# Reordering of ScalarE and TensorE work around the handover from the first layer to the attention layer (LayerNorm high parts, hT evacuation and split, third t chunk)

A Trainium2 kernel in raw Bass, reviewed for correctness before it was run.

## The reference

~~~python
import numpy as np
import jax
import jax.numpy as jnp
def _softmax(x, axis=-1):
    return jax.nn.softmax(x, axis=axis)
def _gelu(x):
    return jax.nn.gelu(x, approximate=True)
def _silu(x):
    return jax.nn.silu(x)
def _sigmoid(x):
    return jax.nn.sigmoid(x)
def _layernorm(x, axis=-1, eps=1e-05):
    m = jnp.mean(x, axis=axis, keepdims=True)
    v = jnp.var(x, axis=axis, keepdims=True)
    return (x - m) / jnp.sqrt(v + eps)
def _scatter_add(tgt, idx, src, axis=0):
    return tgt.at[idx].add(src)
def _segment_sum(src, seg, n):
    return jax.ops.segment_sum(src, seg, n)
kernel_name = 'mk_adj_preln_d4_adj_r2_740d5d'
def setup_inputs(seed: int=0):
    np.random.seed(seed)
    _w = jnp.asarray
    def _rec_inputs():
        import jax
        import jax.numpy as jnp
        _gk = jax.random.key(seed)
        x = -0.0005207 + 1.001 * jax.random.normal(jax.random.fold_in(_gk, 1), (1354, 256), jnp.float32)
        _a = jax.random.bernoulli(jax.random.fold_in(_gk, 2), 0.00295421, (1354, 1354))
        _a = jnp.logical_or(_a, jnp.swapaxes(_a, -1, -2))
        _a = jnp.logical_or(_a, jnp.eye(1354, dtype=bool))
        _af = _a.astype(jnp.float32)
        adj = _af
        return (x, adj)
    x, adj = _rec_inputs()
    def _L0_gnn_setup():
        import jax, jax.numpy as jnp
        import numpy as np
        N = 2048
        D = 256
        H = 4
        NEG = -10000000000.0
        ALPHA = 0.3
        key = jax.random.key(seed)
        ks = jax.random.split(key, 8)
        nodes = jax.random.normal(ks[0], (N, D), dtype=jnp.float32)
        adj = (jax.random.uniform(ks[1], (N, N)) < 0.01).astype(jnp.float32)
        adj = jnp.maximum(adj, jnp.eye(N, dtype=jnp.float32))
        s = 0.05
        W_node = jax.random.normal(ks[2], (D, D), dtype=jnp.float32) * s
        b_node = jnp.zeros((D,), dtype=jnp.float32)
        K = jax.random.normal(ks[3], (H, D, D), dtype=jnp.float32) * s
        A_self = jax.random.normal(ks[4], (H, D), dtype=jnp.float32) * s
        A_neigh = jax.random.normal(ks[5], (H, D), dtype=jnp.float32) * s
        return {'nodes': nodes, 'adj': adj, 'W_node': W_node, 'b_node': b_node, 'K': K, 'A_self': A_self, 'A_neigh': A_neigh, 'num_heads': H}
    _L0_gnn_all = _L0_gnn_setup()
    _L0_gnn_in = {k: v for k, v in _L0_gnn_all.items() if k in ('W_node', 'b_node', 'K', 'A_self', 'A_neigh')}
    del _L0_gnn_all
    def _L1_gnn_setup():
        import jax, jax.numpy as jnp
        import numpy as np
        N = 4096
        D = 256
        key = jax.random.key(seed)
        ks = jax.random.split(key, 6)
        s = 1.0 / np.sqrt(D)
        return {'x': jax.random.normal(ks[0], (N, D), jnp.float32), 'spatial_encoding': jax.random.normal(ks[1], (N, N), jnp.float32), 'edge_encoding': jax.random.normal(ks[2], (N, N), jnp.float32), 'Wq': jax.random.normal(ks[3], (D, D), jnp.float32) * s, 'bq': jnp.zeros((D,), jnp.float32), 'Wk': jax.random.normal(ks[4], (D, D), jnp.float32) * s, 'bk': jnp.zeros((D,), jnp.float32), 'Wv': jax.random.normal(ks[5], (D, D), jnp.float32) * s, 'bv': jnp.zeros((D,), jnp.float32)}
    _L1_gnn_all = _L1_gnn_setup()
    _L1_gnn_in = {k: v for k, v in _L1_gnn_all.items() if k in ('Wq', 'bq', 'Wk', 'bk', 'Wv', 'bv')}
    del _L1_gnn_all
    def _L2_gnn_setup():
        import jax, jax.numpy as jnp
        import numpy as np
        N = 5000
        IN_F = 256
        OUT_F = 256
        key = jax.random.key(seed)
        k1, k2, k3 = jax.random.split(key, 3)
        x = jax.random.normal(k1, (N, IN_F), dtype=jnp.float32)
        adj = jax.random.uniform(k2, (N, N), dtype=jnp.float32)
        stdv = 1.0 / np.sqrt(OUT_F)
        weight = jax.random.uniform(k3, (IN_F, OUT_F), dtype=jnp.float32, minval=-stdv, maxval=stdv)
        t = jnp.ones((1,), dtype=jnp.float32)
        return {'x': x, 'adj': adj, 't': t, 'weight': weight}
    _L2_gnn_all = _L2_gnn_setup()
    _L2_gnn_in = {k: v for k, v in _L2_gnn_all.items() if k in ('t', 'weight')}
    del _L2_gnn_all
    def _L3_gnn_setup():
        import jax, jax.numpy as jnp
        import numpy as np
        EPS = 1e-08
        key = jax.random.key(seed)
        k1, k2, k3, k4 = jax.random.split(key, 4)
        N, IN, OUT = (4096, 256, 256)
        x = jax.random.normal(k1, (N, IN), dtype=jnp.float32)
        adj = jax.random.uniform(k2, (N, N), dtype=jnp.float32)
        W = jax.random.normal(k3, (OUT, IN), dtype=jnp.float32) * (1.0 / np.sqrt(IN))
        b = jax.random.normal(k4, (OUT,), dtype=jnp.float32) * 0.01
        return {'x': x, 'adj': adj, 'W': W, 'b': b}
    _L3_gnn_all = _L3_gnn_setup()
    _L3_gnn_in = {k: v for k, v in _L3_gnn_all.items() if k in ('W', 'b')}
    del _L3_gnn_all
    return {'x': x, 'adj': adj, 'L0_gnn_W_node': _L0_gnn_in['W_node'], 'L0_gnn_b_node': _L0_gnn_in['b_node'], 'L0_gnn_K': _L0_gnn_in['K'], 'L0_gnn_A_self': _L0_gnn_in['A_self'], 'L0_gnn_A_neigh': _L0_gnn_in['A_neigh'], 'L1_gnn_Wq': _L1_gnn_in['Wq'], 'L1_gnn_bq': _L1_gnn_in['bq'], 'L1_gnn_Wk': _L1_gnn_in['Wk'], 'L1_gnn_bk': _L1_gnn_in['bk'], 'L1_gnn_Wv': _L1_gnn_in['Wv'], 'L1_gnn_bv': _L1_gnn_in['bv'], 'L2_gnn_t': _L2_gnn_in['t'], 'L2_gnn_weight': _L2_gnn_in['weight'], 'L3_gnn_W': _L3_gnn_in['W'], 'L3_gnn_b': _L3_gnn_in['b']}
def reference(x, adj, L0_gnn_W_node, L0_gnn_b_node, L0_gnn_K, L0_gnn_A_self, L0_gnn_A_neigh, L1_gnn_Wq, L1_gnn_bq, L1_gnn_Wk, L1_gnn_bk, L1_gnn_Wv, L1_gnn_bv, L2_gnn_t, L2_gnn_weight, L3_gnn_W, L3_gnn_b):
    import jax
    import jax.numpy as jnp
    def _L0_gnn_ref(nodes, adj, W_node, b_node, K, A_self, A_neigh, num_heads):
        import jax, jax.numpy as jnp
        import numpy as np
        N = 2048
        D = 256
        H = 4
        NEG = -10000000000.0
        ALPHA = 0.3
        x = nodes @ W_node + b_node
        feats = jnp.einsum('nd,hdf->hnf', x, K)
        s = jnp.einsum('hnf,hf->hn', feats, A_self) + jnp.einsum('hnf,hf->hn', feats, A_neigh)
        s = jnp.where(s > 0, s, ALPHA * s)
        logits = s[:, :, None] + NEG * (1.0 - adj)[None]
        attn = jax.nn.softmax(logits, axis=-1)
        out = jnp.einsum('hij,hjf->hif', attn, feats)
        out = jnp.mean(out, axis=0)
        return jax.nn.relu(out)
    def _L1_gnn_ref(x, spatial_encoding, edge_encoding, Wq, bq, Wk, bk, Wv, bv):
        import jax, jax.numpy as jnp
        import numpy as np
        N = 4096
        D = 256
        q = x @ Wq.T + bq
        k = x @ Wk.T + bk
        v = x @ Wv.T + bv
        scale = 1.0 / jnp.sqrt(jnp.asarray(q.shape[-1], q.dtype))
        a = q @ k.T * scale + spatial_encoding + edge_encoding
        attn = jax.nn.softmax(a, axis=-1)
        return attn @ v
    def _L2_gnn_ref(x, adj, t, weight):
        import jax, jax.numpy as jnp
        import numpy as np
        N = 5000
        IN_F = 256
        OUT_F = 256
        ts = t[0]
        support = x @ weight
        return (1.0 - ts) * support + ts * (adj @ support)
    def _L3_gnn_ref(x, adj, W, b):
        import jax, jax.numpy as jnp
        import numpy as np
        EPS = 1e-08
        deg = adj.sum(axis=1)
        dis = (deg + EPS) ** (-0.5)
        a_norm = dis[:, None] * adj * dis[None, :]
        h = a_norm @ x
        return h @ W.T + b
    h = jnp.maximum(_layernorm(x, axis=-1), 0.0)
    x = x + _L0_gnn_ref(h, adj, L0_gnn_W_node, L0_gnn_b_node, L0_gnn_K, L0_gnn_A_self, L0_gnn_A_neigh, 4)
    h = jnp.maximum(_layernorm(x, axis=-1), 0.0)
    x = x + _L1_gnn_ref(h, adj, adj, L1_gnn_Wq, L1_gnn_bq, L1_gnn_Wk, L1_gnn_bk, L1_gnn_Wv, L1_gnn_bv)
    h = jnp.maximum(_layernorm(x, axis=-1), 0.0)
    x = x + _L2_gnn_ref(h, adj, L2_gnn_t, L2_gnn_weight)
    h = jnp.maximum(_layernorm(x, axis=-1), 0.0)
    x = x + _L3_gnn_ref(h, adj, L3_gnn_W, L3_gnn_b)
    return x
_drawn_inputs = setup_inputs
def setup_inputs(seed=0):
    import zlib
    import numpy as np
    out = dict(_drawn_inputs(seed))
    spreads = {'L0_gnn_b_node': (0.0, 0.294),
     'L1_gnn_bq': (0.0, 0.8),
     'L1_gnn_bk': (0.0, 0.8),
     'L1_gnn_bv': (0.0, 0.1)}
    factors = {'L1_gnn_Wq': 4.541, 'L1_gnn_Wk': 4.322, 'L3_gnn_b': 8.0}
    for name, (base, spread) in spreads.items():
        noise = np.random.default_rng([zlib.crc32(name.encode()), seed]).standard_normal(out[name].shape)
        drawn = base * np.exp(spread * noise) if base else spread * noise
        out[name] = jnp.asarray(drawn.astype(out[name].dtype))
    for name, factor in factors.items():
        out[name] = (out[name] * factor).astype(out[name].dtype)
    return out
~~~

## The kernel before

This version passed the check below.

Parts that the change does not touch are left out, as marked.

~~~python
from contextlib import ExitStack
import concourse.bass as bass
from concourse import mybir
F32 = mybir.dt.float32
F16 = mybir.dt.float16
ALU = mybir.AluOpType
ACT = mybir.ActivationFunctionType
AX = mybir.AxisListType
P = 128
BANK = 512
NEG = 1.0e10
LN_EPS = 1e-5
DEG_EPS = 1e-8
H_SCALE = 1024.0
T_SCALE = 0.5
W_SCALE = 256.0
LN2_15 = 10.397207708399179
NODE_HEADS = 4
def build(nc, x_in, adj, w_node, b_node, k_heads, wq, bq, wk, wv, bv, t_in, w2, w3, b3, out):
    N, D = x_in.shape
    NB = -(-N // P)
    LAST = N - (NB - 1) * P
    DT = D // P
    CHUNKS = [(c, min(BANK, N - c)) for c in range(0, N, BANK)]
    BPC = BANK // P
    NCH = len(CHUNKS)
    S_UNIT = H_SCALE * T_SCALE * float(D) ** 0.5
    L0_TURN_Y, L0_FIN, L0_HT = 2, 3, 5
    T_STEP = BPC + L0_HT
    T_BANKS = [(2, 5)] + [(6, 7)] * (NCH - 1)
    LOADS = [(0, 5), (5, NB - 1), (NB - 1, NB)]
    RING = 4
    assert NCH == 3 and DT == 2 and LAST > 64
    def rows(b):
        return LAST if b == NB - 1 else P
# ... lines 36 to 38 left out
    with ctx:
        def sb(name, shape, dt=F32):
            return ctx.enter_context(nc.sbuf_tensor(name, shape, dt))
        def sem(name):
            return ctx.enter_context(nc.semaphore(name))
# ... lines 44 to 111 left out
        ps = ctx.enter_context(nc.psum_tensor("ps", [P, 8, BANK], F32))
        ps_flat = ps[:, :, :].rearrange("p a b -> p (a b)")
        ps16 = ps_flat.bitcast(F16)
        TRIPLES = (0, 3 * BANK)
# ... lines 116 to 195 left out
        def wait_centred(eng, n):
            if n < NB and n % 2 == 0:
                eng.wait_ge(centred0_act, n // 2 + 1)
            else:
                eng.wait_ge(centred_ready, n // 2 + 1 if n < NB else NB // 2 + n - NB + 1)
        def wait_hi(eng, n):
            if n < NB and n % 2:
                eng.wait_ge(hi0_pool, n // 2 + 1)
            else:
# ... lines 205 to 252 left out
        def _(pool):
# ... lines 254 to 329 left out
            for s in range(NB + L0_HT + 1):
                if 0 <= s - L0_FIN < NB:
                    ln_scale(NB + s - L0_FIN)
                if s == T_STEP:
                    t_hi(0)
                if 0 <= s - L0_HT and s < NB:
                    split_hT(s - L0_HT)
            def scale_adj(b):
                adj_landed(pool, NB + b)
                if b >= 2:
                    pool.wait_ge(logits_ready, NB + b - 1)
                g.tensor_scalar(adj_scaled[0:rows(b), b % 2, :], adj_rows[0:rows(b), (NB + b) % 3, :],
                                2.0, S_UNIT, ALU.mult, ALU.mult).then_inc(adj_scaled_ready, 1)
            def add_bias(layer, b, bias):
                r = rows(b)
                wait_centred(pool, layer * NB + b)
                g.tensor_tensor(x[0:r, b, :], x[0:r, b, :], bias[0:r, :], ALU.add).then_inc(xb_ready, 1)
            pool.wait_ge(w_loaded["bv"], 16)
            pool.wait_ge(x_added, NB)
            scale_adj(0)
            scale_adj(1)
            for s in range(NB + 4):
                if s < NCH - 1:
                    t_hi(s + 1)
                if 0 <= s - 4 < NB:
                    ln_scale(2 * NB + s - 4)
                if 2 <= s + 1 < NB:
                    scale_adj(s + 1)
                if s < NB:
                    add_bias(1, s, bv_all)
            for b in range(NB):
                r = rows(b)
                pool.wait_ge(deg_ready, b + 1)
                g.tensor_scalar(deg_eps[0:r, b:b + 1], deg[0:r, b:b + 1], 1.0, DEG_EPS, ALU.mult, ALU.add
                                ).then_inc(dege_ready, 1)
                pool.wait_ge(dege_ready, b + 1)
                g.tensor_tensor(dis[0:r, b:b + 1], deg_eps[0:r, b:b + 1], minus_half[0:r, 0:1], ALU.pow
                                ).then_inc(dis_ready, 1)
            pool.wait_ge(w_loaded["b3"], 16)
            for b in range(NB):
                ln_scale(3 * NB + b)
            for b in range(NB):
                add_bias(3, b, b3_all)
        @block.scalar
        def _(act):
            s_ = nc.scalar
            def ln_hi(n):
                layer, b = divmod(n, NB)
                r = rows(b)
                wait_centred(act, n)
                if layer:
                    act.wait_ge(rstd_ready, n - NB + 1)
                else:
                    act.wait_ge(rstd0_ready, load_of(b) + 1)
                if layer >= 2:
                    act.wait_ge(y_mm, NB * (layer - 1))
                s_.activation(h_parts[0:r, layer % 2, b, 0, :], centred_of(n)[0:r, :], ACT.Copy,
                              scale=rstd[0:r, n:n + 1]).then_inc(hi_ready, 1)
            def exp0(b):
                r = rows(b)
                act.wait_ge(shift_ready, b + 1)
                adj_landed(act, b)
                if b >= 2:
                    act.wait_ge(p_turned, b - 1)
                s_.activation(p_hi[0:r, b % 2, :], adj_rows[0:r, b % 3, :], ACT.Exp, bias=shift[0:r, b:b + 1],
                              scale=NEG, accum_out=den[0:r, b:b + 1]).then_inc(exp_ready, 1)
            def out_pT0(b):
                act.wait_ge(p_turned, b + 1)
                if b >= 2:
                    act.wait_ge(y_mm, b - 1)
                s_.activation(pT[:, b % 2, 0:NB * P].rearrange("p (j i) -> p j i", j=NB)[:, :, 0:rows(b)],
                              ps_turned[b % 2][:, 0:NB, 0:rows(b)], ACT.Copy).then_inc(pT_ready, 1)
            def degree(b):
                r = rows(b)
                adj_landed(act, NB + b)
                if b:
                    act.wait_ge(deg_ready, b)
                if b >= 2:
                    act.wait_ge(adj_turned, b - 1)
                s_.activation(adj16[0:r, b % 2, :], adj_rows[0:r, (NB + b) % 3, :], ACT.Copy,
                              accum_out=deg[0:r, b:b + 1]).then_inc(deg_ready, 1)
            def out_adjT(b):
                act.wait_ge(adj_turned, b + 1)
                if b == 0:
                    act.wait_ge(lo_ready, NB)
                src = ps_turned[(b + 1) % 2]
                s_.activation(adjT[:, 0:NB - 1, cols(b)], src[:, 0:NB - 1, 0:rows(b)], ACT.Copy)
                s_.activation(adjT[0:LAST, NB - 1, cols(b)], src[0:LAST, NB - 1, 0:rows(b)], ACT.Copy
                              ).then_inc(adjT_ready, 1)
            def out_y(n):
                r = rows(n % NB)
                act.wait_ge(y_mm, n + 1)
                act.wait_ge(rden_ready, n + 1)
                if n >= 2:
                    act.wait_ge(y_turned, n - 1)
                to = y_rows[0:r, n % 2, :] if n < NB else y16[0:r, n % 2, 0, :]
                s_.activation(to, ps_y[0:r, :], ACT.Copy, scale=rden[0:r, n:n + 1]
                              ).then_inc(y_ready, 1)
            def out_yT(n):
                r = rows(n % NB)
                act.wait_ge(y_turned, n + 1)
                if n >= 2:
                    act.wait_ge(fin_mm, n - 1)
                if n < NB:
                    s_.activation(yT[:, n % 2, :, 0:r], ps_yT[:, :, 0:r], ACT.Copy).then_inc(yT_ready, 1)
                else:
                    s_.activation(yT16[:, n % 2, :, 0:r], ps_yT16[:, :, 0:r], ACT.Copy).then_inc(yT_ready, 1)
            def out_hT(b):
                act.wait_ge(hT_mm, b + 1)
                s_.activation(hT32[:, :, cols(b)], ps[:, 2, 0:DT * P].rearrange("p (d r) -> p d r", d=DT)[:, :, 0:rows(b)],
                              ACT.Copy).then_inc(hT32_ready, 1)
            def hT_hi(b):
                act.wait_ge(hT32_ready, b + 1)
                s_.activation(hT[:, 0, :, cols(b)], hT32[:, :, cols(b)], ACT.Copy).then_inc(hThi_ready, 1)
            def out_t(c):
                a, w = CHUNKS[c]
                for d in range(DT):
                    act.wait_ge(t_mm, DT * c + d + 1)
                    if c:
                        act.wait_ge(tTlo_ready, c)
                    s_.activation(t32[:, d, 0:w], ps[:, T_BANKS[c][d], 0:w], ACT.Identity, bias=mb_qk[:, d:d + 1],
                                  scale=T_SCALE / (H_SCALE * W_SCALE)).then_inc(t32_ready, 1)
            def out_weight(to, bank, done, count, ready, scale=1.0):
                act.wait_ge(done, count)
                s_.activation(to, ps[:, bank, :].rearrange("p (e f) -> p e f", e=DT), ACT.Copy, scale=scale
                              ).then_inc(ready, 1)
            def out_weights(s):
                if s == 0:
                    out_weight(wn_T[:, :, :], 5, wt_mm, 1, wt_ready)
                    out_weight(cut32[1], 2, wt_mm, 2, wt_ready, W_SCALE)
                    out_weight(w_fin[:, 3], 7, wt_mm, 3, wt_ready, 1.0 / H_SCALE)
                if s == 1:
                    out_weight(cut32[0], 2, wprod_mm, 1, wprod_ready, W_SCALE)
                if s == 2:
                    out_weight(w_fin[:, 0], 5, wprod_mm, 2, wprod_ready)
                    act.wait_ge(wprod_mm, 3)
                    s_.activation(bias0[:, :], ps[:, 2, 0:D], ACT.Copy).then_inc(wprod_ready, 1)
                if s == 3:
                    act.wait_ge(wprod_mm, 4)
                    s_.activation(mb_qk[:, :], ps[:, 2, 0:DT], ACT.Copy, scale=T_SCALE).then_inc(wprod_ready, 1)
                if s == 4:
                    act.wait_ge(w_loaded["w2"], 16)
                    s_.activation(w_fin[:, 2], w_fin[:, 2], ACT.Copy, scale=1.0 / H_SCALE).then_inc(w2_ready, 1)
            def ln_centre_act(b):
                r = rows(b)
                act.wait_ge(mmean_ready, load_of(b) + 1)
                s_.activation(centred_of(b)[0:r, :], x[0:r, b, :], ACT.Relu, bias=minus_mean[0:r, b:b + 1]
                              ).then_inc(centred0_act, 1)
            for b in range(0, NB, 2):
                ln_centre_act(b)
                if b == 4:
                    ln_hi(0)
                    ln_hi(2)
                    exp0(0)
            ln_hi(4)
            ln_hi(6)
            out_pT0(0)
            exp0(1)
            ln_hi(8)
            ln_hi(10)
            for s in range(NB + L0_HT + 1):
                if s == 1:
                    out_pT0(1)
                    out_y(0)
                if 0 < s < NB - 1:
                    exp0(s + 1)
                if 1 < s < NB:
                    out_pT0(s)
                if 0 <= s - L0_TURN_Y < NB:
                    out_yT(s - L0_TURN_Y)
                if s == NB:
                    degree(0)
                if 1 <= s - 1 < NB:
                    out_y(s - 1)
                out_weights(s)
                if 0 <= s - L0_FIN < NB:
                    ln_hi(NB + s - L0_FIN)
                if s == T_STEP:
                    out_t(0)
                if 0 <= s - L0_HT < NB:
                    out_hT(s - L0_HT)
                    if s >= NB:
                        hT_hi(s - L0_HT)
                if s == NB + 1:
                    out_adjT(0)
            def exp1(b):
                r = rows(b)
                n = NB + b
                act.wait_ge(shift_ready, n + 1)
                if b >= 2:
                    act.wait_ge(p_turned, n - 1)
                    act.wait_ge(plo_ready, b - 1)
                s_.activation(p_hi[0:r, b % 2, :], logits[0:r, b % 2, :], ACT.Exp, bias=shift[0:r, n:n + 1]
                              ).then_inc(exp_ready, 1)
                s_.activation(p_f32[0:r, b % 2, :], logits[0:r, b % 2, :], ACT.Exp, bias=shift[0:r, n:n + 1],
                              accum_out=den[0:r, n:n + 1]).then_inc(exp32_ready, 1)
            for s in range(NB + 4):
                if 0 <= s - 3 < NB:
                    out_y(NB + s - 3)
                if 1 <= s - 2 < NB:
                    out_adjT(s - 2)
                if 0 <= s - 4 < NB:
                    ln_hi(2 * NB + s - 4)
                if 1 < s < NB:
                    degree(s)
                if 0 <= s - 3 < NB:
                    out_yT(NB + s - 3)
                if s < NB:
                    exp1(s)
                if s == 1:
                    degree(s)
                if s < NCH - 1:
                    out_t(s + 1)
            act.wait_ge(omt_ready, 1)
            for b in range(NB):
                act.wait_ge(hT_mm, NB + b + 1)
                s_.activation(hT32[:, :, cols(b)],
                              ps[:, 6 + b % 2, 0:DT * P].rearrange("p (d r) -> p d r", d=DT)[:, :, 0:rows(b)],
                              ACT.Copy, scale=one_minus_t[:, 0:1]
                              ).then_inc(hT32_ready, 1)
            for b in range(NB):
                ln_hi(3 * NB + b)
            for c, (a, w) in enumerate(CHUNKS):
                act.wait_ge(big_mm, NCH + c + 1)
                s_.activation(yT_all[:, 1, a:a + w], ps_big[:, 1, a:a + w], ACT.Copy).then_inc(big_out_act, 1)
        @block.vector
        def _(dve):
            v = nc.vector
            def ln_stats(n):
                layer, b = divmod(n, NB)
                r = rows(b)
                if layer == 0:
                    dve.wait_ge(x_loaded[load_of(b)], 16)
                else:
                    dve.wait_ge(x_added, n - NB + 1)
                v.bn_stats(stats[0:r, n, :], x[0:r, b, :]).then_inc(stats_ready, 1)
                if layer:
                    ln_aggr(n)
            def ln_aggr(n):
                r = rows(n % NB)
                dve.wait_ge(stats_ready, n + 1)
                v.bn_aggr(mean_var[0:r, n, :], stats[0:r, n, :]).then_inc(mv_ready, 1)
            def ln_centre(n):
                layer, b = divmod(n, NB)
                r = rows(b)
                dve.wait_ge(mv_ready, n + 1)
                if n >= NB + RING:
                    dve.wait_ge(lo_ready, n - RING + 1)
                v.tensor_scalar(centred_of(n)[0:r, :], x[0:r, b, :], mean_var[0:r, n, 0:1], 0.0,
                                ALU.subtract, ALU.max).then_inc(centred_ready, 1)
            def ln_lo(n):
                layer, b = divmod(n, NB)
                r = rows(b)
                wait_hi(dve, n)
                wait_centred(dve, n)
                if layer >= 2:
                    dve.wait_ge(y_mm, NB * (layer - 1))
                v.scalar_tensor_tensor(out=h_parts[0:r, layer % 2, b, 1, :], in0=centred_of(n)[0:r, :],
                                       scalar=rstd[0:r, n:n + 1], in1=h_parts[0:r, layer % 2, b, 0, :],
                                       op0=ALU.mult, op1=ALU.subtract).then_inc(lo_ready, 1)
            def max0(b):
                r = rows(b)
                adj_landed(dve, b)
                v.tensor_reduce(row_max[0:r, b:b + 1], adj_rows[0:r, b % 3, :], AX.X, ALU.max).then_inc(max_ready, 1)
                dve.wait_ge(max_ready, b + 1)
                v.tensor_scalar(shift[0:r, b:b + 1], row_max[0:r, b:b + 1], -NEG, None, ALU.mult
                                ).then_inc(shift_ready, 1)
            def out_pT(n):
                b = n % NB
                to = pT[:, n % 2, :].rearrange("p (k j i) -> p k j i", k=2, i=P)
                src = ps_turned[b % 2].rearrange("p (k j) i -> p k j i", k=2)
                dve.wait_ge(p_turned, n + 1)
                dve.wait_ge(y_mm, n - 1)
                v.tensor_copy(to[:, :, 0:NB - 1, 0:rows(b)], src[:, :, 0:NB - 1, 0:rows(b)])
                v.tensor_copy(to[0:LAST, :, NB - 1, 0:rows(b)], src[0:LAST, :, NB - 1, 0:rows(b)]).then_inc(pT_ready, 1)
            def inverse(n):
                r = rows(n % NB)
                if n < NB:
                    dve.wait_ge(exp_ready, n + 1)
                else:
                    dve.wait_ge(exp32_ready, n - NB + 1)
                v.reciprocal(rden[0:r, n:n + 1], den[0:r, n:n + 1]).then_inc(rden_ready, 1)
            def hT_lo(b):
                dve.wait_ge(hThi_ready, b + 1)
                v.tensor_tensor(hT[:, 1, :, cols(b)], hT32[:, :, cols(b)], hT[:, 0, :, cols(b)],
                                ALU.subtract).then_inc(hTlo_ready, 1)
            def t_lo(c):
                a, w = CHUNKS[c]
                dve.wait_ge(t32_ready, 2 * c + 2)
                dve.wait_ge(tThi_ready, c + 1)
                v.tensor_tensor(tT[:, 1, :, a:a + w], t32[:, :, 0:w], tT[:, 0, :, a:a + w],
                                ALU.subtract).then_inc(tTlo_ready, 1)
            def add0(b):
                r = rows(b)
                dve.wait_ge(fin_mm, b + 1)
                if b == 0:
                    dve.wait_ge(wprod_ready, 3)
                if b >= 2:
                    dve.wait_ge(x_added, b - 1)
                v.tensor_tensor(head_out[0:r, b % 2, :], ps[0:r, 5, 0:D], bias0[0:r, :], ALU.add
                                ).then_inc(head_ready, 1)
                dve.wait_ge(head_ready, b + 1)
                v.scalar_tensor_tensor(out=x[0:r, b, :], in0=head_out[0:r, b % 2, :], scalar=0.0, in1=x[0:r, b, :],
                                       op0=ALU.max, op1=ALU.add).then_inc(x_added, 1)
            for at in TRIPLES:
                v.memset(ps_flat[:, at + (NB - 1) * P // 2:at + NB * P // 2], 0.0).then_inc(ps_cleared, 1)
            for b in range(NB):
                ln_stats(b)
                if b:
                    ln_aggr(b - 1)
                if b == 7:
                    max0(0)
            ln_aggr(NB - 1)
            ln_centre(1)
            ln_centre(3)
            max0(1)
            for b in range(5, NB, 2):
                ln_centre(b)
            for b in range(NB):
                ln_lo(b)
            inverse(0)
            for s in range(NB + L0_HT + 1):
                if s < NB - 2:
                    max0(s + 2)
                if 0 <= s - L0_FIN - 1 and s <= NB:
                    ln_lo(NB + s - L0_FIN - 1)
                if 0 <= s - L0_FIN < NB:
                    add0(s - L0_FIN)
                    ln_stats(NB + s - L0_FIN)
                    ln_centre(NB + s - L0_FIN)
                if 0 < s < NB:
                    inverse(s)
                if NB <= s - 1 < NB + L0_HT:
                    hT_lo(s - 1 - L0_HT)
                if NB <= s < NB + L0_FIN:
                    ln_lo(NB + s - L0_FIN)
                if s == T_STEP:
                    t_lo(0)
            def logits_max(b):
                r = rows(b)
                n = NB + b
                dve.wait_ge(scores_mm, b + 1)
                dve.wait_ge(adj_scaled_ready, b + 1)
                if b >= 2:
                    dve.wait_ge(exp32_ready, b - 1)
                v.tensor_tensor_reduce(logits[0:r, b % 2, :], ps_scores[b % 2][0:r, :], adj_scaled[0:r, b % 2, :],
                                       1.0 / S_UNIT, -3.0e38, ALU.add, ALU.max, row_max[0:r, n:n + 1]
                                       ).then_inc(max_ready, 1)
                dve.wait_ge(max_ready, n + 1)
                v.tensor_scalar(shift[0:r, n:n + 1], row_max[0:r, n:n + 1], -1.0, LN2_15, ALU.mult, ALU.add
                                ).then_inc(shift_ready, 1)
# ... lines 681 to 756 left out
        def _(pe):
# ... lines 758 to 814 left out
            def weigh(n):
# ... lines 816 to 826 left out
                for j in range(NB):
                    if n == 0:
                        pe.wait_ge(lo_ready, j + 1)
                    for k, (pp, hp) in enumerate(terms):
                        tile = pT[0:rows(j), n % 2, (pp * NB + j) * P:(pp * NB + j) * P + r]
                        last = t.matmul(ps_y[0:r, :], tile, h_parts[0:rows(j), layer % 2, j, hp, :],
                                        start=(j == 0 and k == 0), stop=(j == NB - 1 and k == len(terms) - 1))
                last.then_inc(y_mm, 1)
            def turn_y(n):
                r = rows(n % NB)
                pe.wait_ge(y_ready, n + 1)
                if n >= NB + 1:
                    pe.wait_ge(x_added, n)
                elif n:
                    pe.wait_ge(yT_ready, n)
                else:
                    pe.wait_ge(wt_ready, 3)
                if n < NB:
                    for d in range(DT):
                        last = t.transpose(ps_yT[:, d, 0:r], y_rows[0:r, n % 2, d * P:(d + 1) * P], ident32[0:r, 0:r])
                else:
                    pe.wait_ge(ylo_ready, n - NB + 1)
                    for part in range(2):
                        for d in range(DT):
                            last = t.transpose(ps_yT16[:, part * DT + d, 0:r],
                                               y16[0:r, n % 2, part, d * P:(d + 1) * P], ident16[0:r, 0:r])
                last.then_inc(y_turned, 1)
            def final(n, bank, left):
                layer, b = divmod(n, NB)
                r = rows(b)
                for d in range(DT):
                    last = t.matmul(ps[0:r, bank, 0:D], left(d), w_fin[:, layer, d, :],
                                    start=(d == 0), stop=(d == DT - 1))
                last.then_inc(fin_mm, 1)
            def final_att(n, bank):
                pe.wait_ge(yT_ready, n + 1)
                if n == 0:
                    pe.wait_ge(wprod_ready, 2)
                if bank == 5 and n:
                    pe.wait_ge(head_ready, n)
                    if n + L0_FIN > T_STEP:
                        pe.wait_ge(t32_ready, DT)
                if n < NB:
                    final(n, bank, lambda d: yT[:, n % 2, d, 0:rows(n % NB)])
                    return
                r = rows(n % NB)
                if n == NB:
                    pe.wait_ge(cut_lo_ready, 1)
                terms = [(d, yp, wp) for d in range(DT) for yp, wp in ((0, 0), (0, 1), (1, 0))]
                for k, (d, yp, wp) in enumerate(terms):
                    last = t.matmul(ps[0:r, bank, 0:D], yT16[:, n % 2, yp * DT + d, 0:r], wv_T[:, wp, d, :],
                                    start=(k == 0), stop=(k == len(terms) - 1))
                last.then_inc(fin_mm, 1)
            def turn_h(n, bank):
                layer, b = divmod(n, NB)
                r = rows(b)
                pe.wait_ge(lo_ready, n + 1)
                for d in range(DT):
                    for part in range(2):
                        last = t.matmul(ps[:, bank, d * P:d * P + r],
                                        h_parts[0:r, layer % 2, b, part, d * P:(d + 1) * P],
                                        ident16[0:r, 0:r], start=(part == 0), stop=(part == 1))
                last.then_inc(hT_mm, 1)
            def make_t(c, halves=range(DT)):
                a, w = CHUNKS[c]
                last_block = min((c + 1) * BPC, NB)
                pe.wait_ge(hTlo_ready, last_block)
                pe.wait_ge(cut_lo_ready, 2)
                pe.wait_ge(head_ready, min(last_block + L0_HT - L0_FIN + 1, NB))
                if c:
                    pe.wait_ge(yT_ready, NB)
                for m in halves:
                    if c > 1:
                        pe.wait_ge(t32_ready, DT * (c - 1) + m + 1)
                    terms = [(d, mp, hp) for d in range(DT) for mp, hp in ((0, 0), (0, 1), (1, 0))]
                    for k, (d, mp, hp) in enumerate(terms):
                        last = t.matmul(ps[:, T_BANKS[c][m], 0:w], m_qk[:, mp, d, m * P:(m + 1) * P],
                                        hT[:, hp, d, a:a + w], start=(k == 0), stop=(k == len(terms) - 1))
                    last.then_inc(t_mm, 1)
            def scores(b, chunks):
                r = rows(b)
                pe.wait_ge(pT_ready, NB if b == 0 else NB + b - 1)
                if b == 0 and NCH - 1 in chunks:
                    pe.wait_ge(hT32_ready, NB)
                if b == 1:
                    pe.wait_ge(adjT_ready, 1)
                    if NCH - 1 in chunks:
                        pe.wait_ge(head_ready, NB)
                pe.wait_ge(tTlo_ready, b // BPC + 1)
                for c in chunks:
                    a, w = CHUNKS[c]
                    if b <= 1:
                        pe.wait_ge(hTlo_ready, min((c + 1) * BPC, NB))
                    terms = [(d, tp, hp) for d in range(DT) for tp, hp in ((0, 0), (0, 1), (1, 0))]
                    for k, (d, tp, hp) in enumerate(terms):
                        last = t.matmul(ps[0:r, 3 * (b % 2) + c, 0:w], tT[:, tp, d, cols(b)], hT[:, hp, d, a:a + w],
                                        start=(k == 0), stop=(k == len(terms) - 1))
                if NCH - 1 in chunks:
                    last.then_inc(scores_mm, 1)
            def gather(layer, j):
                par, r = layer % 2, rows(j)
                if layer == 2 and j == 0:
                    pe.wait_ge(logits_ready, 2 * NB)
                    pe.wait_ge(pT_ready, 2 * NB)
                    pe.wait_ge(adjT_ready, NB)
                pe.wait_ge(lo_ready, layer * NB + j + 1)
                if j < NB - 1:
                    for d in range(DT):
                        for part in range(2):
                            left = h_parts[0:r, par, j, part, d * P:(d + 1) * P]
                            for a, w in CHUNKS:
                                t.matmul(ps_big[:, d, a:a + w], left, adjT[0:r, j, a:a + w],
                                         start=(j == 0 and part == 0), stop=False)
                    return
                for a, w in CHUNKS:
                    for d in range(DT):
                        for part in range(2):
                            left = h_parts[0:r, par, j, part, d * P:(d + 1) * P]
                            last = t.matmul(ps_big[:, d, a:a + w], left, adjT[0:r, j, a:a + w],
                                            start=False, stop=(part == 1))
                    last.then_inc(big_mm, 1)
            pe.wait_ge(ident_ready, 4)
            pe.wait_ge(ps_cleared, 2)
            for s in range(NB + L0_HT + 1):
                if 0 <= s - L0_FIN < NB:
                    final_att(s - L0_FIN, 5)
                if s in (1, 2):
                    weigh(s - 1)
                if s < NB:
                    turn0(s)
                if s == 0:
                    prepare_weights(0)
                if 0 <= s - L0_TURN_Y < NB:
                    turn_y(s - L0_TURN_Y)
                if 2 <= s - 1 < NB:
                    weigh(s - 1)
                if s:
                    prepare_weights(s)
                if s == T_STEP:
                    make_t(0)
                if s == NB + 1:
                    turn_adj(0)
                if s == NB + 2:
                    scores(0, [0])
                if s == NB + 3:
                    scores(0, [1])
                b = s - L0_HT
                if 0 <= b < NB:
                    if b == 0:
                        pe.wait_ge(wprod_ready, 4)
                    else:
                        pe.wait_ge(hT32_ready, b)
                        if s >= T_STEP:
                            pe.wait_ge(t32_ready, 1)
                    turn_h(NB + b, 2)
                if s == NB + 2:
                    scores(1, [0])
                if s == NB + 4:
                    scores(1, [1])
            def turn1(b):
                n = NB + b
                if b:
                    pe.wait_ge(adjT_ready, b)
                pe.wait_ge(exp_ready, n + 1)
                turn(ps_turned[b % 2], p_hi[:, b % 2, :], b, 0)
                pe.wait_ge(plo_ready, b + 1)
                turn(ps_turned[b % 2], p_lo[:, b % 2, :], b, NB).then_inc(p_turned, 1)
            for s in range(NB + 4):
                if 0 <= s - 4 < NB:
                    final_att(NB + s - 4, 7)
                if s == 0:
                    scores(0, [NCH - 1])
                    scores(1, [NCH - 1])
                    make_t(1)
                if 2 <= s < NB:
                    scores(s, range(NCH))
                if 0 <= s - 1 < NB:
                    turn1(s - 1)
                if s == 1:
                    make_t(2)
                if s <= NB:
                    if 0 <= s - 3:
                        turn_y(NB + s - 3)
                    if 0 <= s - 2:
                        weigh(NB + s - 2)
                if s == NB + 1:
                    weigh(NB + s - 2)
                    turn_y(NB + s - 3)
                    gather(2, 0)
                if s == NB + 2:
                    gather(2, 1)
                    turn_y(NB + s - 3)
                    gather(2, 2)
                if 1 <= s - 1 < NB:
                    turn_adj(s - 1)
            for j in range(NB):
                if j == 1:
                    pe.wait_ge(x_added, 2 * NB)
                if j >= 2:
                    pe.wait_ge(hT32_ready, NB + j - 1)
                turn_h(2 * NB + j, 6 + j % 2)
                if j % 2 and 3 + j // 2 < NB:
                    gather(2, 3 + j // 2)
            for j in range(3 + NB // 2, NB):
                gather(2, j)
            def final_big(layer, b):
                c = b // BPC
                if layer == 2:
                    pe.wait_ge(big_out, DT * (c + 1))
                    if b == 0:
                        pe.wait_ge(w2_ready, 1)
                else:
                    pe.wait_ge(big_out, DT * NCH + c + 1)
                    pe.wait_ge(big_out_act, c + 1)
                if b >= 2:
                    pe.wait_ge(x_added, layer * NB + b - 1)
                final(layer * NB + b, 6 + b % 2, lambda d: yT_all[:, d, cols(b)])
            nxt = 5
            for b in range(nxt):
                final_big(2, b)
            pe.wait_ge(big_out, DT * NCH)
            for j in range(NB):
                gather(3, j)
                for b in range(nxt, min(nxt + 2, NB)):
                    final_big(2, b)
                nxt += 2
            pe.wait_ge(x_added, 3 * NB)
            for b in range(NB):
                final_big(3, b)
INS = ["x", "adj", "L0_gnn_W_node", "L0_gnn_b_node", "L0_gnn_K", "L1_gnn_Wq", "L1_gnn_bq", "L1_gnn_Wk",
       "L1_gnn_Wv", "L1_gnn_bv", "L2_gnn_t", "L2_gnn_weight", "L3_gnn_W", "L3_gnn_b"]
def kernel(**inputs):
    import numpy as np
    import concourse.bacc as bacc
    from concourse.bass_utils import run_bass_kernel_spmd
    nc = bacc.Bacc("TRN2", target_bir_lowering=False, num_devices=1)
    arrays, args = {}, []
    for name in INS:
        a = np.ascontiguousarray(inputs[name])
        arrays[f"in_{name}"] = a
        args.append(nc.dram_tensor(f"in_{name}", a.shape, mybir.dt.from_np(a.dtype), kind="ExternalInput").ap())
    args.append(nc.dram_tensor("out_x", inputs["x"].shape, F32, kind="ExternalOutput").ap())
    build(nc, *args)
    r = run_bass_kernel_spmd(nc, [arrays], core_ids=[0])
    return r.results[0]["out_x"]
~~~

## The change

The change shortens two waits where the graph-attention layer hands over to the dense attention layer. On ScalarE, once the steps pass `NB`, the evacuation and fp16 split of `hT` and the first `out_adjT` go ahead of the LayerNorm high part, which waits on a longer chain through VectorE and GpSimd. On TensorE, `make_t(2)` moves into `turn1(0)` between the `p_hi` and `p_lo` transposes. The matmuls then fill the time that `p_lo` needs to be produced.

~~~diff
--- before.py
+++ after.py
@@ -501,9 +501,9 @@
                     degree(0)
                 if 1 <= s - 1 < NB:
                     out_y(s - 1)
                 out_weights(s)
-                if 0 <= s - L0_FIN < NB:
+                if s < NB and 0 <= s - L0_FIN:
                     ln_hi(NB + s - L0_FIN)
                 if s == T_STEP:
                     out_t(0)
                 if 0 <= s - L0_HT < NB:
@@ -511,8 +511,10 @@
                     if s >= NB:
                         hT_hi(s - L0_HT)
                 if s == NB + 1:
                     out_adjT(0)
+                if NB <= s < NB + L0_FIN:
+                    ln_hi(NB + s - L0_FIN)
             def exp1(b):
                 r = rows(b)
                 n = NB + b
                 act.wait_ge(shift_ready, n + 1)
@@ -988,8 +990,10 @@
                 if b:
                     pe.wait_ge(adjT_ready, b)
                 pe.wait_ge(exp_ready, n + 1)
                 turn(ps_turned[b % 2], p_hi[:, b % 2, :], b, 0)
+                if b == 0:
+                    make_t(2)
                 pe.wait_ge(plo_ready, b + 1)
                 turn(ps_turned[b % 2], p_lo[:, b % 2, :], b, NB).then_inc(p_turned, 1)
             for s in range(NB + 4):
                 if 0 <= s - 4 < NB:
@@ -1001,10 +1005,8 @@
                 if 2 <= s < NB:
                     scores(s, range(NCH))
                 if 0 <= s - 1 < NB:
                     turn1(s - 1)
-                if s == 1:
-                    make_t(2)
                 if s <= NB:
                     if 0 <= s - 3:
                         turn_y(NB + s - 3)
                     if 0 <= s - 2:
~~~

## The check

The check is the build for the chip, then a run in the instruction-level simulator with its race detector on. The run must end, and the outputs must be finite and agree with the reference within bounds. The ways it can end:

A. it passes
B. a data race: two accesses to the same memory (SBUF, PSUM or DRAM) that nothing orders, a PSUM bank conflict among them
C. a semaphore race: a wait that different increments can meet, or an increment or clear that is not ordered with a wait and can change what the wait sees
D. deadlock or hang: instructions wait on each other for ever, whether the build finds the cycle, the simulator stops, or the run times out
E. NaN or inf turns up in an output or on the way
F. wrong values: finite, but they differ from the reference by more than the check allows
G. a read of memory that was never written or still holds another tile's data, or an access out of bounds
H. the build refuses the kernel: no space, an operand or instruction that the hardware rules do not allow, or a check of the builder such as low-precision accumulation
I. the chip stops the program with an error

## The review, before the run

Sizes: N=1354 gives NB=11, LAST=74, chunks of 512, 512 and 330, T_STEP=9. The first ScalarE loop runs s=0..16.

**Coverage of `ln_hi`.** The old guard ran s=3..13. The new code runs s=3..10 in the old place and s=11..13 at the end of the step. Each of n=11..21 is still issued once and in order, so `hi_ready` counts are unchanged. Safe.

**Deadlock on ScalarE.**
- s=11: `out_hT(6)` needs `turn_h(17)`, hence `lo_ready` 18, hence `ln_hi(17)`, issued at s=9.
- s=12: `out_hT(7)` needs `ln_hi(18)` from s=10. `out_adjT(0)` needs `turn_adj(0)` at PE step 12, which comes before `turn_h(18)`.
- s=13: `out_hT(8)` needs `ln_hi(19)`, now at the end of s=11.
- s=14: `out_hT(9)` needs `ln_hi(20)` from s=12.

VectorE's `hT_lo(6)` at its s=12 follows `ln_lo(19)`. No cycle found.

**`make_t(2)` inside `turn1(0)`.** It writes banks 6 and 7, while `ps_turned[0]` lies in banks 0 to 2. Its waits are `hTlo_ready` 11, `cut_lo_ready` 2, `head_ready` 11, `yT_ready` 11 and `t32_ready` 3 and 4. `out_t(1)` supplies the last two right after `exp1(0)`, and nothing there needs `p_turned` 12. `out_t(2)` still waits `tTlo_ready` 2 before reusing `t32`. Banks 6 and 7 are next written by `weigh` and `turn_y`, later on PE. Safe.

**`hThi_ready`, the place of least trust.** Two engines increment it. VectorE's `hT_lo(6)` waits for 7, yet ScalarE calls `hT_hi` only for blocks 6..10. GpSimd's `split_hT(0..5)` must therefore supply the first six. Its body is not shown. By the file's pattern (`pool.wait_ge(dege_ready, b + 1)`), it should issue the high copy with an increment, wait `hThi_ready >= b+1`, then subtract. The Trainium skill's GPSIMD reference says consecutive Pool instructions are no barrier between its cores, so a Pool dependency that crosses cores cannot rest on program order alone.

For block 5 that wait is for 6. It is sound only if ScalarE's `hT_hi(6)` cannot increment first.
- Before the change, ScalarE at s=11 ran `ln_hi(19)` first. Its `act.wait_ge(rstd_ready, n - NB + 1)` needs 9, supplied by GpSimd's `ln_scale(19)` at Pool step 11. That follows `split_hT(5)` at Pool step 10, so the increment came after the wait.
- Now `hT_hi(6)` precedes `ln_hi(19)`. The newest GpSimd fact ScalarE holds is `rstd_ready >= 8` from `ln_hi(18)`. Pool step 10 issues `ln_scale(18)` before `split_hT(5)`, so only blocks 0..4 are ordered.

Other paths do not close it.
- `hT_hi(6)` itself waits only for `hT32_ready` 7, ScalarE's own count.
- `out_hT(6)` waits `hT_mm` 7. `turn_h(17)` behind it waits `lo_ready` 18, `hT32_ready` 6 and `t32_ready` 1.
- `make_t(0)` waited `hTlo_ready` only to 4.
- VectorE's `t_lo(0)` saw `t_hi(0)`, which precedes `split_hT(4)`.
- `degree(0)` waits for an adjacency load, and `out_y(10)` and `out_yT(9)` wait on PE and VectorE.

Five GpSimd increments plus ScalarE's sixth can thus satisfy the wait for 6 before block 5's high half is written. In likely timing GpSimd wins, so values would probably be right, but nothing enforces it.

The later consumer is still covered. `hT_lo(6)` follows `ln_lo(19)`, which follows `ln_hi(19)` and so `split_hT(5)`. That also keeps `hTlo_ready` ordered between GpSimd and VectorE.

**Data, shapes, numerics.** Operands, indices and arithmetic are unchanged. Columns of `hT32` and `hT` are disjoint per block. No new buffer appears, and `make_t`'s accumulation groups keep their `start`/`stop`.

Chances: A 24, B 7, C 60, D 4, E 1, F 1, G 2, H 1, I 0.

Forecast: C

## The result

The version failed with a semaphore race.

~~~text
SemaphoreRace: Activation (I-753) increments semaphore 169:hThi_ready from 6 to 7 and is not ordered after Pool (I-257)'s wait for it >= 6, which can be met by Pool (I-255) (incremented it to 6) and also by this update: on hardware the wait may pass after either.
~~~

## The repair

A later version passed the same check. Against the failing version:

~~~diff
--- before.py
+++ after.py
@@ -21,19 +21,19 @@
     NB = -(-N // P)
     LAST = N - (NB - 1) * P
     DT = D // P
     CHUNKS = [(c, min(BANK, N - c)) for c in range(0, N, BANK)]
     BPC = BANK // P
     NCH = len(CHUNKS)
     S_UNIT = H_SCALE * T_SCALE * float(D) ** 0.5
     L0_TURN_Y, L0_FIN, L0_HT = 2, 3, 5
     T_STEP = BPC + L0_HT
-    T_BANKS = [(2, 5)] + [(6, 7)] * (NCH - 1)
+    T_BANKS = [(5, 2)] + [(6, 7)] * (NCH - 1)
     LOADS = [(0, 5), (5, NB - 1), (NB - 1, NB)]
     RING = 4
     assert NCH == 3 and DT == 2 and LAST > 64
     def rows(b):
         return LAST if b == NB - 1 else P
     def cols(b):
         return slice(b * P, b * P + rows(b))
     ctx = ExitStack()
     with ctx:
@@ -434,18 +434,19 @@
                     s_.activation(yT[:, n % 2, :, 0:r], ps_yT[:, :, 0:r], ACT.Copy).then_inc(yT_ready, 1)
                 else:
                     s_.activation(yT16[:, n % 2, :, 0:r], ps_yT16[:, :, 0:r], ACT.Copy).then_inc(yT_ready, 1)
             def out_hT(b):
                 act.wait_ge(hT_mm, b + 1)
                 s_.activation(hT32[:, :, cols(b)], ps[:, 2, 0:DT * P].rearrange("p (d r) -> p d r", d=DT)[:, :, 0:rows(b)],
                               ACT.Copy).then_inc(hT32_ready, 1)
             def hT_hi(b):
                 act.wait_ge(hT32_ready, b + 1)
+                act.wait_ge(hTlo_ready, NB - L0_HT)
                 s_.activation(hT[:, 0, :, cols(b)], hT32[:, :, cols(b)], ACT.Copy).then_inc(hThi_ready, 1)
             def out_t(c):
                 a, w = CHUNKS[c]
                 for d in range(DT):
                     act.wait_ge(t_mm, DT * c + d + 1)
                     if c:
                         act.wait_ge(tTlo_ready, c)
                     s_.activation(t32[:, d, 0:w], ps[:, T_BANKS[c][d], 0:w], ACT.Identity, bias=mb_qk[:, d:d + 1],
                                   scale=T_SCALE / (H_SCALE * W_SCALE)).then_inc(t32_ready, 1)
@@ -498,24 +499,24 @@
                 if 0 <= s - L0_TURN_Y < NB:
                     out_yT(s - L0_TURN_Y)
                 if s == NB:
                     degree(0)
                 if 1 <= s - 1 < NB:
                     out_y(s - 1)
                 out_weights(s)
                 if s < NB and 0 <= s - L0_FIN:
                     ln_hi(NB + s - L0_FIN)
-                if s == T_STEP:
-                    out_t(0)
                 if 0 <= s - L0_HT < NB:
                     out_hT(s - L0_HT)
                     if s >= NB:
                         hT_hi(s - L0_HT)
+                if s == T_STEP:
+                    out_t(0)
                 if s == NB + 1:
                     out_adjT(0)
                 if NB <= s < NB + L0_FIN:
                     ln_hi(NB + s - L0_FIN)
             def exp1(b):
                 r = rows(b)
                 n = NB + b
                 act.wait_ge(shift_ready, n + 1)
                 if b >= 2:
@@ -659,19 +660,19 @@
                     add0(s - L0_FIN)
                     ln_stats(NB + s - L0_FIN)
                     ln_centre(NB + s - L0_FIN)
                 if 0 < s < NB:
                     inverse(s)
                 if NB <= s - 1 < NB + L0_HT:
                     hT_lo(s - 1 - L0_HT)
                 if NB <= s < NB + L0_FIN:
                     ln_lo(NB + s - L0_FIN)
-                if s == T_STEP:
+                if s == T_STEP + 1:
                     t_lo(0)
             def logits_max(b):
                 r = rows(b)
                 n = NB + b
                 dve.wait_ge(scores_mm, b + 1)
                 dve.wait_ge(adj_scaled_ready, b + 1)
                 if b >= 2:
                     dve.wait_ge(exp32_ready, b - 1)
                 v.tensor_tensor_reduce(logits[0:r, b % 2, :], ps_scores[b % 2][0:r, :], adj_scaled[0:r, b % 2, :],
@@ -861,19 +862,19 @@
                                     start=(d == 0), stop=(d == DT - 1))
                 last.then_inc(fin_mm, 1)
             def final_att(n, bank):
                 pe.wait_ge(yT_ready, n + 1)
                 if n == 0:
                     pe.wait_ge(wprod_ready, 2)
                 if bank == 5 and n:
                     pe.wait_ge(head_ready, n)
                     if n + L0_FIN > T_STEP:
-                        pe.wait_ge(t32_ready, DT)
+                        pe.wait_ge(t32_ready, 1)
                 if n < NB:
                     final(n, bank, lambda d: yT[:, n % 2, d, 0:rows(n % NB)])
                     return
                 r = rows(n % NB)
                 if n == NB:
                     pe.wait_ge(cut_lo_ready, 1)
                 terms = [(d, yp, wp) for d in range(DT) for yp, wp in ((0, 0), (0, 1), (1, 0))]
                 for k, (d, yp, wp) in enumerate(terms):
                     last = t.matmul(ps[0:r, bank, 0:D], yT16[:, n % 2, yp * DT + d, 0:r], wv_T[:, wp, d, :],
@@ -883,27 +884,29 @@
                 layer, b = divmod(n, NB)
                 r = rows(b)
                 pe.wait_ge(lo_ready, n + 1)
                 for d in range(DT):
                     for part in range(2):
                         last = t.matmul(ps[:, bank, d * P:d * P + r],
                                         h_parts[0:r, layer % 2, b, part, d * P:(d + 1) * P],
                                         ident16[0:r, 0:r], start=(part == 0), stop=(part == 1))
                 last.then_inc(hT_mm, 1)
-            def make_t(c, halves=range(DT)):
+            def make_t(c):
                 a, w = CHUNKS[c]
                 last_block = min((c + 1) * BPC, NB)
                 pe.wait_ge(hTlo_ready, last_block)
                 pe.wait_ge(cut_lo_ready, 2)
                 pe.wait_ge(head_ready, min(last_block + L0_HT - L0_FIN + 1, NB))
                 if c:
                     pe.wait_ge(yT_ready, NB)
-                for m in halves:
+                for m in range(DT):
+                    if c == 0 and m == 1:
+                        pe.wait_ge(hT32_ready, T_STEP - L0_HT + 1)
                     if c > 1:
                         pe.wait_ge(t32_ready, DT * (c - 1) + m + 1)
                     terms = [(d, mp, hp) for d in range(DT) for mp, hp in ((0, 0), (0, 1), (1, 0))]
                     for k, (d, mp, hp) in enumerate(terms):
                         last = t.matmul(ps[:, T_BANKS[c][m], 0:w], m_qk[:, mp, d, m * P:(m + 1) * P],
                                         hT[:, hp, d, a:a + w], start=(k == 0), stop=(k == len(terms) - 1))
                     last.then_inc(t_mm, 1)
             def scores(b, chunks):
                 r = rows(b)
@@ -958,35 +961,35 @@
                     turn0(s)
                 if s == 0:
                     prepare_weights(0)
                 if 0 <= s - L0_TURN_Y < NB:
                     turn_y(s - L0_TURN_Y)
                 if 2 <= s - 1 < NB:
                     weigh(s - 1)
                 if s:
                     prepare_weights(s)
-                if s == T_STEP:
-                    make_t(0)
                 if s == NB + 1:
                     turn_adj(0)
                 if s == NB + 2:
                     scores(0, [0])
                 if s == NB + 3:
                     scores(0, [1])
                 b = s - L0_HT
                 if 0 <= b < NB:
                     if b == 0:
                         pe.wait_ge(wprod_ready, 4)
                     else:
                         pe.wait_ge(hT32_ready, b)
-                        if s >= T_STEP:
-                            pe.wait_ge(t32_ready, 1)
+                        if s > T_STEP:
+                            pe.wait_ge(t32_ready, DT)
                     turn_h(NB + b, 2)
+                if s == T_STEP:
+                    make_t(0)
                 if s == NB + 2:
                     scores(1, [0])
                 if s == NB + 4:
                     scores(1, [1])
             def turn1(b):
                 n = NB + b
                 if b:
                     pe.wait_ge(adjT_ready, b)
                 pe.wait_ge(exp_ready, n + 1)
~~~

## Which parts matter

Each of these was run through the same check:

- the repair without its part at lines 870 to 870 (from `pe.wait_ge(t32_ready, DT)`) of the failing version: passed the check
- only the part of the repair at lines 30 to 30 (from `T_BANKS = [(2, 5)] + [(6, 7)] * (NCH - 1)`) of the failing version: failed with a data race ("PsumBankConflict: PSUM bank conflict (core 0): Activation READ(ps) and the earlier PE WRITE(ps) both use PSUM bank 2, partitions 0-31, and nothing orders them: the earlier instruction is PE instruction #396 and engine Activation is only synchronized with PE instructions through #392. Two engines may not access one 2048-byte PSUM bank within the same 32-partition quadrant at the same time, reads included and whether or not their bytes overlap (here partitions 0-127 on PE and 0-127 on Activation): the bank is one single-ported RAM per partition and the har")
- only the part of the repair at lines 443 to 508 (from `s_.activation(hT[:, 0, :, cols(b)], hT32[:, :, cols(b)], ACT.Copy).the`) of the failing version: deadlocked ("DeadlockException: Deadlock detected! / simulate(): machine quiescent with 18 timeline(s) still parked — deadlock: /   core 0 I-1366: parked on SemWait { wait: SyncWait { sync_type: semaphore, id: 172, ant_name: Some("t32_ready"), wait_mode: sem_ge_imm, wait_value: Some(2), wait_reg: None }, receive_overhead_ns: 11 }")
- only the part of the repair at lines 513 to 668 (from `if s == NB + 1:`) of the failing version: failed with a data race ("RaceCondition: Single-core race (core 0) / WRITE(t32) without proper synchronization with prior op WRITE(t32) which is Activation instruction #71, but this WRITE is only synchronized with Activation instructions through #70. / Prior Instruction I-723 : ACT Activation wait:S[t_mm]>=2 out=[dt.float32@t32_set+512:[[1024, 128], [1, 512]]] in=[dt.float32@ps_set+2560:[[4096, 128], [1, 512]], dt.float32@mb_qk_set+1:[[2, 128], [1, 1]], 0.0000019073486328125, 0] func=ActivationFunctionType.Identity  update:S[t32_ready]++1")
- only the part of the repair at lines 892 to 900 (from `def make_t(c, halves=range(DT)):`) of the failing version: deadlocked ("DeadlockException: Deadlock detected! / simulate(): machine quiescent with 31 timeline(s) still parked — deadlock: /   core 0 I-1365: parked on SemWait { wait: SyncWait { sync_type: semaphore, id: 172, ant_name: Some("t32_ready"), wait_mode: sem_ge_imm, wait_value: Some(2), wait_reg: None }, receive_overhead_ns: 11 }")
- only the part of the repair at lines 967 to 984 (from `if s == T_STEP:`) of the failing version: produced NaN or inf ("NonfiniteError: hT has 32282 nonfinite elements, 98.516845703125%")

## Why

**The fault.** `hThi_ready` has two incrementing engines. GpSimd's loop calls `split_hT(s - L0_HT)` under `if 0 <= s - L0_HT and s < NB`. With NB=11 and L0_HT=5 that is s=5..10, blocks 0..5. ScalarE calls `hT_hi(s - L0_HT)` under `if s >= NB`, so it handles blocks 6..10. The body of `split_hT` is left out, but the tool message shows what it does for the last of its blocks: Pool increments the semaphore to 6 (I-255), then waits for `>= 6` (I-257). The step from 6 to 7 (I-753) is therefore ScalarE's first increment, `hT_hi(6)` at s=11.

The wait for 6 is sound only if ScalarE's first increment cannot come before Pool's sixth. Before the change, step 11 on ScalarE ran `ln_hi(19)` first. Its `act.wait_ge(rstd_ready, n - NB + 1)` asks for 9, which fits `ln_scale(19)` at GpSimd's s=11, after `split_hT(5)` at s=10. That wait, written for `rstd`, also ordered the semaphore.

The change puts `ln_hi` for s=11..13 at the end of the step, under `if NB <= s < NB + L0_FIN:`. Now `hT_hi(6)` precedes `ln_hi(19)`. The last such wait before it is in `ln_hi(18)`, for 8. In GpSimd's step 10, `ln_scale(18)` comes before `split_hT(5)`, so that wait proves nothing about block 5. `act.wait_ge(hT32_ready, b + 1)` counts ScalarE's own increments. Five Pool increments plus ScalarE's one can make 6, and the checker says so.

**The repair.** `act.wait_ge(hTlo_ready, NB - L0_HT)` in `hT_hi` asks for 6. `make_t` waits for up to 11 of `hTlo_ready`, and VectorE's `hT_lo` supplies only blocks 6..10, so the first six belong to GpSimd's splits. `hT_lo(6)` waits for `hThi_ready` 7, which needs `hT_hi(6)` first, so VectorE cannot meet the wait. Reaching 6 means the subtract of block 5 is done, and hence that Pool's wait has passed. This is a real ordering edge, not a silencing. The moved `ln_hi` and the moved `make_t(2)` both stay.

**The rest of the repair.** The swap of `T_BANKS[0]`, the moves of `out_t(0)`, `t_lo(0)` and `make_t(0)`, and the changed `t32_ready` and `hT32_ready` waits form a second rearrangement, around PSUM banks 2 and 5. By reading, none of them orders ScalarE after `split_hT(5)`. The run without the part at line 870 passed, so that part is not needed.

**What the part runs show.** Each part run singly fails in a way that fits a half-applied rearrangement.
- The part at 443 to 508 holds the new wait, but it also deletes `out_t(0)` from its old place without putting it back. It parks on `t32_ready` 2.
- The part at 513 to 668 leaves `out_t(0)` called twice, and `t32` is rewritten unsynchronised.
- The bank swap alone leaves `pe.wait_ge(t32_ready, 1)` guarding bank 2 when it now holds the second half.
- In the part at 892 to 900, `make_t(0)` waits for `hT32_ready` 5. `turn_h(NB + 4)`, which that count needs, comes later in the same PE step.
- The part at 967 to 984 lets `make_t(0)` write bank 2 before `out_hT(4)` has read it. The tool reports nonfinite `hT`.

**Not settled.** No run has the new wait by itself. The smallest repair the evidence supports is that one line added to the failing version (not run). By reading it adds no cycle, since `split_hT(5)` needs only ScalarE's steps up to 10. The single-part runs stopped on other faults, so they do not show whether the semaphore race was still present in them.

## On a chip

Harm is possible but not shown: the tool message says that on hardware the wait may pass after either increment, and GpSimd could then subtract before its own high copy of block 5 is complete. The GPSIMD Engine Reference of the Trainium skill warns of stale reads when a Pool instruction reads partitions that a different core wrote; if the split is elementwise, each core reads its own partitions, so that warning may not apply, and the body of `split_hT` is left out. ScalarE's increment would also have to overtake Pool's, which no run shows.

## The review in hindsight

The review forecast C and named the very pair of instructions: `hT_hi(6)` on ScalarE against the wait for 6 in `split_hT(5)`. The deciding step was to count the two incrementers of `hThi_ready` and then ask what the moved `ln_hi` had been ordering: "The newest GpSimd fact ScalarE holds is `rstd_ready >= 8` from `ln_hi(18)`." It then tried the other paths, through `hT_mm`, `hTlo_ready` 4 and `t_lo(0)`, and found none that reaches GpSimd's step 10. It inferred the increment-then-wait shape of the hidden body from `dege_ready`, and the tool message confirmed it.

One argument is weaker than it looks. "so a Pool dependency that crosses cores cannot rest on program order alone" is true, but a copy followed by a subtract over the same partitions need not cross cores. The semaphore race does not depend on it, only the question of harm on a chip.

Its clearance of `make_t(2)` inside `turn1(0)` agrees with the repair, which leaves that move in place and passes.

## What to carry to other kernels

When a block of work moves within one engine's program, list every wait inside it and ask which later increments on that engine relied on it, including semaphores the block never names. Where two engines increment a semaphore, a wait meant for the first engine's counts is sound if the second engine's first increment is ordered after that wait, or after the increments that the wait counts. Where the handover rests on an unrelated wait, give it its own: here, a wait on the count that the first engine raises after its last wait. When such a repair arrives mixed with another rearrangement, a failing part run says little about the original fault, because a half-applied reordering breaks in ways of its own.
